# A change to a kernel

A Trainium2 kernel in Tile for eight cores. Each change is traced through the code before it is run; then its result is given, and at the end why.

## The inputs

From the reference program:

~~~python
kernel_name = 'mk_cond_resid_d2_seqx_r4_3406df'
~~~

The reference program's inputs, by name, type and shape, before any split over the cores:

~~~text
x: bfloat16 [8, 256, 512]
cond_2048: bfloat16 [8, 512]
L0_cond_W_emb: bfloat16 [512, 1024]
L0_cond_b_emb: bfloat16 [1024]
L0_cond_g_norm: bfloat16 [512]
L0_cond_W_qkv: bfloat16 [512, 1536]
L0_cond_g_q: bfloat16 [32]
L0_cond_g_k: bfloat16 [32]
L0_cond_W_out: bfloat16 [512, 512]
L1_cond_Wq: bfloat16 [16, 256, 16]
L1_cond_Wk: bfloat16 [16, 256, 16]
L1_cond_Wv: bfloat16 [16, 256, 16]
L1_cond_Wo: bfloat16 [256, 256]
~~~

## The kernel

This version passes the check below.

~~~python
from contextlib import ExitStack
from concourse import bass, mybir
from concourse.libnrt import (
    PhysicalAddress,
    get_dma_mask_from_physical,
    logical_to_physical_core_id,
)
BF = mybir.dt.bfloat16
F32 = mybir.dt.float32
ACT = mybir.ActivationFunctionType
OP = mybir.AluOpType
AX = mybir.AxisListType
ET = mybir.EngineType
CORES = 8
def input_shard_spec():
    b8 = ("core_a", "core_b", "hbm")
    return {"x": (b8, None, None), "cond_2048": (b8, None)}
def kernel(tc, ins, outs):
    nc = tc.nc
    out = outs[0]
    x, cond = ins["x"], ins["cond_2048"]
    with ExitStack() as st:
        P = st.enter_context(tc.sbuf_pool(name="sb", bufs=1))
        W = st.enter_context(tc.sbuf_pool(name="work", bufs=3))
        PS = st.enter_context(tc.psum_pool(name="ps", bufs=1))
        def big():
            return PS.tile([128, 1024], F32, name="big", tag="big", bufs=2)
        def bank(dtype=F32):
            n = 512 if dtype == F32 else 1024
            return PS.tile([128, n], dtype, name="bank", tag="bank", bufs=4)
        every = P.tile([128, CORES, 1024], BF, name="every")
        osb = P.tile([128, 2, 512], BF, name="osb")
        nc.scalar.preload_act_table_set("natural_log_exp_and_others")
        xs = P.tile([128, 2, 512], BF, name="xs")
        cst = P.tile([18, 128], BF, name="cst")
        wemb = P.tile([128, 4, 1024], BF, name="wemb")
        wqkv = P.tile([128, 4, 1536], BF, name="wqkv")
        wout = P.tile([128, 4, 512], BF, name="wout")
        w1 = P.tile([128, 2, 48], BF, name="w1")
        w1v = P.tile([128, 2, 16], BF, name="w1v")
        wo = P.tile([128, 2, 256], BF, name="wo")
        hbc = P.tile([128, 512], BF, name="hbc")
        we = ins["L0_cond_W_emb"][:, :].rearrange("(c p) n -> p c n", p=128)
        wq = ins["L0_cond_W_qkv"][:, :].rearrange("(c p) n -> p c n", p=128)
        nc.sync.dma_start(out=xs[:, 0, :], in_=x[0, 0:128, :])
        nc.scalar.dma_start(out=xs[:, 1, :], in_=x[0, 128:256, :])
        nc.sync.dma_start(out=cst[0:4, :], in_=cond[:, :].rearrange("o (c p) -> (o c) p", p=128))
        nc.sync.dma_start(out=wemb[:, 0:2, :], in_=we[:, 0:2, :])
        nc.sync.dma_start(out=wemb[:, 2:4, :], in_=we[:, 2:4, :])
        nc.scalar.dma_start(out=cst[4:8, :], in_=ins["L0_cond_g_norm"][:].rearrange("(c p) -> c p", p=128))
        nc.scalar.dma_start(out=cst[8:16, :], in_=ins["L0_cond_b_emb"][:].rearrange("(c p) -> c p", p=128))
        for i, n in enumerate(("L0_cond_g_q", "L0_cond_g_k")):
            nc.gpsimd.dma_start(out=cst[16 + i:17 + i, :].rearrange("o (r d) -> o r d", d=32),
                                in_=ins[n][:].rearrange("(o r d) -> o r d", o=1, r=1).broadcast_to([1, 4, 32]))
        nc.gpsimd.memset(w1[:], 0.0)
        nc.gpsimd.dma_start(out=hbc[:], in_=cond[:, :].broadcast_to([128, 512]))
        for hf in range(2):
            for i in range(2):
                s = slice(i * 512 + hf * 256, i * 512 + hf * 256 + 256)
                nc.sync.dma_start(out=wqkv[:, :, s], in_=wq[:, :, s])
            if hf == 0:
                nc.sync.dma_start(out=wqkv[:, :, 1024:1536], in_=wq[:, :, 1024:1536])
        nc.sync.dma_start(out=wout[:], in_=ins["L0_cond_W_out"][:, :].rearrange("(c p) n -> p c n", p=128))
        nc.sync.dma_start(out=wo[:], in_=ins["L1_cond_Wo"][:, :].rearrange("(c p) n -> p c n", p=128))
        nc.gpsimd.dma_start(out=w1[:, :, 0:16], in_=ins["L1_cond_Wq"][1, :, :].rearrange("(c p) n -> p c n", p=128))
        nc.gpsimd.dma_start(out=w1[:, :, 32:48], in_=ins["L1_cond_Wk"][1, :, :].rearrange("(c p) n -> p c n", p=128))
        nc.gpsimd.dma_start(out=w1v[:], in_=ins["L1_cond_Wv"][1, :, :].rearrange("(c p) n -> p c n", p=128))
        warm = P.tile([128, 512], BF, name="warm")
        nc.vector.memset(warm[:], 0.0)
        ident = P.tile([128, 128], BF, name="ident")
        nc.gpsimd.memset(ident[:], 0.0)
        nc.gpsimd.affine_select(out=ident[:], in_=ident[:], compare_op=OP.not_equal, fill=1.0,
                                base=0, pattern=[[-1, 128]], channel_multiplier=1)
        blk = P.tile([128, 128], BF, name="blk")
        nc.vector.memset(blk[:], 0.0)
        for r in range(4):
            nc.vector.memset(blk[32 * r:32 * r + 32, 32 * r:32 * r + 32], 1.0 / 32)
        eps = P.tile([128, 1], F32, name="eps")
        nc.vector.memset(eps[:], 1e-6)
        v = P.tile([128, 2, 16, 33], BF, name="v")
        nc.vector.memset(v[:, :, :, 32:33], 1.0)
        v1 = P.tile([128, 4, 17], BF, name="v1")
        nc.vector.memset(v1[:, :, 16:17], 1.0)
        pw = big()
        for _ in range(20):
            nc.tensor.matmul(pw[:, 0:512], warm[:, 0:128], warm[:], start=True, stop=True)
        ssq = P.tile([128, 2], F32, name="ssq")
        rstd = P.tile([128, 2], F32, name="rstd")
        lns = P.tile([128, 2], F32, name="lns")
        xn = P.tile([128, 2, 512], BF, name="xn")
        for t in range(2):
            junk = W.tile([128, 512], BF, name="junk")
            nc.scalar.activation(junk[:], xs[:, t, :], ACT.Square, accum_out=ssq[:, t:t + 1])
        nc.scalar.activation(lns[:], ssq[:], ACT.Ln, scale=1.0 / 512, bias=eps[:])
        nc.scalar.activation(rstd[:], lns[:], ACT.Exp, scale=-0.5)
        for t in range(2):
            nc.vector.tensor_scalar(xn[:, t, :], xs[:, t, :], rstd[:, t:t + 1], None, OP.mult)
        pc = bank(BF)
        nc.tensor.transpose(pc[:, 0:18], cst[:], ident[0:18, 0:18])
        cc = P.tile([128, 18], F32, name="cc")
        nc.vector.tensor_copy(cc[:], pc[:, 0:18])
        ccol = P.tile([128, 4], BF, name="ccol")
        nc.vector.tensor_copy(ccol[:], pc[:, 0:4])
        pts = []
        for h in range(2):
            pt = bank(BF)
            for i in range(2):
                c = 2 * h + i
                for t in range(2):
                    nc.tensor.transpose(pt[:, i * 256 + t * 128:i * 256 + (t + 1) * 128], xn[:, t, c * 128:(c + 1) * 128], ident[:])
            pts.append(pt)
        pm = bank()
        for c in range(8):
            for k in range(4):
                nc.tensor.matmul(pm[:, c:c + 1], wemb[:, k, c * 128:(c + 1) * 128], ccol[:, k:k + 1],
                                 start=(k == 0), stop=(k == 3))
        mod = P.tile([128, 8], F32, name="mod")
        nc.vector.tensor_tensor(mod[:], pm[:, 0:8], cc[:, 8:16], OP.add)
        amul = P.tile([128, 4], F32, name="amul")
        nc.vector.scalar_tensor_tensor(amul[:], mod[:, 0:4], 1.0, cc[:, 4:8], OP.add, OP.mult)
        xm = P.tile([128, 4, 256], BF, name="xm")
        for c in range(4):
            src = pts[c // 2][:, (c % 2) * 256:(c % 2) * 256 + 256]
            if c % 2:
                nc.scalar.activation(xm[:, c, :], src, ACT.Identity, scale=amul[:, c:c + 1], bias=mod[:, 4 + c:5 + c])
            else:
                nc.vector.tensor_scalar(xm[:, c, :], src, amul[:, c:c + 1], mod[:, 4 + c:5 + c], OP.mult, OP.add)
        for r in (32, 64, 96):
            pass
        qa = P.tile([128, 512], BF, name="qa")
        ka = P.tile([128, 512], BF, name="ka")
        nc.gpsimd.memset(qa[:], 0.0)
        nc.gpsimd.memset(ka[:], 0.0)
        for r in (32, 64, 96):
            nc.gpsimd.memset(qa[r:r + 1, :], 1.0)
        b = P.tile([128, 512], F32, name="b")
        nc.gpsimd.tensor_scalar(b[:], hbc[:], 1.0, 1e30, OP.subtract, OP.mult)
        nbm = P.tile([128, 1], F32, name="nbm")
        nc.vector.tensor_reduce(nbm[:], b[:], AX.X, OP.max, negate=True)
        nc.gpsimd.tensor_copy(ka[32:33, :], b[32:33, :])
        for r in (64, 96):
            b1 = P.tile([128, 512], BF, name=f"b1_{r}")
            nc.gpsimd.tensor_copy(b1[r:r + 1, :], b[r:r + 1, :])
            nc.gpsimd.tensor_tensor(b[r:r + 1, :], b[r:r + 1, :], b1[r:r + 1, :], OP.subtract)
            if r == 96:
                nc.gpsimd.tensor_copy(b1[r:r + 1, :], b[r:r + 1, :])
                nc.gpsimd.tensor_tensor(b[r:r + 1, :], b[r:r + 1, :], b1[r:r + 1, :], OP.subtract)
            nc.gpsimd.tensor_copy(ka[r:r + 1, :], b[r:r + 1, :])
        for c in range(4):
            d = slice(c * 128, (c + 1) * 128)
            nc.gpsimd.tensor_tensor(wout[:, c, d], wout[:, c, d], ident[:], OP.add)
        qk = P.tile([128, 4, 512], BF, name="qk")
        def do_qk(c):
            pq = bank()
            for i in range(2):
                for k in range(4):
                    nc.tensor.matmul(pq[:, i * 256:(i + 1) * 256],
                                     wqkv[:, k, i * 512 + c * 128:i * 512 + (c + 1) * 128], xm[:, k, :],
                                     start=(k == 0), stop=(k == 3))
            sq = W.tile([128, 512], BF, name="sq")
            nc.scalar.activation(sq[:], pq[:], ACT.Square)
            psq = bank()
            nc.tensor.matmul(psq[:], blk[:], sq[:], start=True, stop=True)
            ln = W.tile([128, 512], F32, name="ln")
            nc.scalar.activation(ln[:], psq[:], ACT.Ln, bias=eps[:])
            rs = W.tile([128, 512], F32, name="rs")
            nc.scalar.activation(rs[:], ln[:], ACT.Exp, scale=-0.5)
            for i in range(2):
                s = slice(i * 256, (i + 1) * 256)
                nc.vector.scalar_tensor_tensor(qk[:, c, s], pq[:, s], cc[:, 16 + i:17 + i], rs[:, s], OP.mult, OP.mult)
        def do_v(t):
            pv = bank()
            for k in range(4):
                nc.tensor.matmul(pv[:], xm[:, k, t * 128:(t + 1) * 128], wqkv[:, k, 1024:1536],
                                 start=(k == 0), stop=(k == 3))
            nc.vector.tensor_copy(v[:, t, :, 0:32], pv[:].rearrange("p (h d) -> p h d", d=32))
        o = P.tile([128, 4, 2, 128], BF, name="o")
        oT = P.tile([128, 4, 256], BF, name="oT")
        def attend(c):
            po = bank()
            pov = po[:, 0:264].rearrange("p (t h d) -> p t h d", t=2, h=4)
            for p in range(2):
                S = big()
                Sv = S[:].rearrange("p (i j q) -> p i j q", i=2, j=2)
                for j in range(2):
                    for i in range(2):
                        r = 2 * p + i
                        rr = slice(32 * r, 32 * r + 32)
                        nc.tensor.matmul(Sv[:, i, j, :], qk[rr, c, 256 + j * 128:256 + (j + 1) * 128], qk[rr, c, 0:256],
                                         start=True, stop=True)
                E = W.tile([128, 2, 2, 256], BF, name="E")
                nc.scalar.activation(E[:].rearrange("p i j q -> p (i j q)"), S[:], ACT.Exp, scale=32.0 ** -0.5)
                for i in range(2):
                    r = 2 * p + i
                    for t in range(2):
                        for j in range(2):
                            nc.tensor.matmul(pov[:, t, r, :], E[:, i, j, t * 128:(t + 1) * 128], v[:, j, 4 * c + r, :],
                                             start=(j == 0), stop=(j == 1))
            rz = W.tile([128, 2, 4, 1], F32, name="rz")
            nc.vector.reciprocal(rz[:], pov[:, :, :, 32:33])
            nc.vector.tensor_tensor(o[:, c].rearrange("p t (h d) -> p t h d", h=4), pov[:, :, :, 0:32],
                                    rz[:].broadcast_to([128, 2, 4, 32]), OP.mult)
            pt = bank(BF)
            for t in range(2):
                nc.tensor.transpose(pt[:, t * 128:(t + 1) * 128], o[:, c, t, :], ident[:])
            nc.vector.tensor_copy(oT[:, c, :], pt[:, 0:256])
        do_qk(0)
        do_v(0)
        do_v(1)
        for c in range(4):
            if c < 3:
                do_qk(c + 1)
            attend(c)
        sel = P.tile([128, 16], BF, name="sel")
        with nc.allow_low_precision("0/1 selection"):
            nc.vector.tensor_reduce(sel[:], ident[:].rearrange("p (g d) -> p d g", d=16), AX.X, OP.add)
        pwo = bank()
        for k in range(2):
            nc.tensor.matmul(pwo[0:16, 0:256], sel[:], wo[:, k, :], start=(k == 0), stop=(k == 1))
        woe = P.tile([16, 256], BF, name="woe")
        nc.vector.tensor_copy(woe[:], pwo[0:16, 0:256])
        y0 = P.tile([128, 2, 512], BF, name="y0")
        for t in range(2):
            py = bank()
            for c in range(4):
                nc.tensor.matmul(py[:], oT[:, c, t * 128:(t + 1) * 128], wout[:, c, :], start=(c == 0), stop=(c == 3))
            nc.vector.tensor_tensor(y0[:, t, :], py[:], xs[:, t, :], OP.add)
        p1 = bank()
        for t in range(2):
            nc.tensor.matmul(p1[0:48, :], w1[:, t, :], y0[:, t, :], start=(t == 0), stop=(t == 1))
        nc.vector.tensor_tensor(ka[0:16, :], p1[32:48, :], hbc[0:16, :], OP.mult)
        nc.scalar.activation(qa[0:16, :], p1[0:16, :], ACT.Copy, scale=0.25)
        pv1 = bank()
        for a in range(4):
            for t in range(2):
                nc.tensor.matmul(pv1[:, a * 16:(a + 1) * 16], y0[:, t, a * 128:(a + 1) * 128], w1v[:, t, :],
                                 start=(t == 0), stop=(t == 1))
        nc.vector.tensor_copy(v1[:, :, 0:16], pv1[:, 0:64].rearrange("p (a d) -> p a d", d=16))
        po1 = bank()
        po1v = po1[:, 0:68].rearrange("p (a d) -> p a d", d=17)
        E1 = P.tile([128, 4, 512], BF, name="E1")
        for h in range(2):
            S = big()
            for i in range(2):
                k = 2 * h + i
                nc.tensor.matmul(S[:, i * 512:(i + 1) * 512], ka[0:97, k * 128:(k + 1) * 128], qa[0:97, :], start=True, stop=True)
                nc.scalar.activation(E1[:, k, :], S[:, i * 512:(i + 1) * 512], ACT.Exp, bias=nbm[:])
        for a in range(4):
            for k in range(4):
                nc.tensor.matmul(po1v[:, a, :], E1[:, k, a * 128:(a + 1) * 128], v1[:, k, :],
                                 start=(k == 0), stop=(k == 3))
        rz1 = P.tile([128, 4, 1], F32, name="rz1")
        nc.vector.reciprocal(rz1[:], po1v[:, :, 16:17])
        rzm = P.tile([128, 4, 1], F32, name="rzm")
        nc.vector.tensor_tensor(rzm[:], rz1[:], cc[:, 0:4].rearrange("p (a o) -> p a o", o=1), OP.mult)
        hn = P.tile([128, 4, 16], BF, name="hn")
        nc.vector.tensor_tensor(hn[:], po1v[:, :, 0:16], rzm[:].broadcast_to([128, 4, 16]), OP.mult)
        pht = bank(BF)
        for a in range(4):
            nc.tensor.transpose(pht[0:16, a * 128:(a + 1) * 128], hn[:, a, :], ident[:])
        hT = P.tile([16, 512], BF, name="hT")
        nc.vector.tensor_copy(hT[:], pht[0:16, 0:512])
        for e in range(2):
            po = bank()
            nc.tensor.matmul(po[:], woe[:, e * 128:(e + 1) * 128], hT[:], start=True, stop=True)
            nc.vector.tensor_tensor(osb[:, e, :], po[:], y0[:, e, :], OP.add)
        ov = out[:, :, :].rearrange("r (c p) s -> p r c s", p=128)
        ev = every[:].rearrange("p r (c s) -> p r c s", c=2)
        with tc.collective(replica_groups=[list(range(CORES))], shared_outs=[every[:]], sems=7) as cc_:
            for arm in tc.SwitchCoreId([ET.Pool, ET.SP, ET.Activation], n=512):
                rank = arm.logical % CORES
                root = logical_to_physical_core_id(arm.logical - rank, arm.node_id_4, trn_type="TRN2")
                if rank == 0:
                    nc.sync.dma_start(out=ov[:, 0], in_=osb[:])
                    cc_.wait_entry_barrier(synchronizes=[every[:]])
                    for r in range(1, CORES):
                        src = logical_to_physical_core_id(arm.logical + r, arm.node_id_4, trn_type="TRN2")
                        m = get_dma_mask_from_physical(src, root)
                        cc_.wait_inc(cc_.sems[r - 1], bin(m).count("1"), acquire=[every[:, r, :]])
                        eng = nc.sync if r % 2 else nc.scalar
                        eng.dma_start(out=ov[:, r], in_=ev[:, r])
                else:
                    pa = PhysicalAddress.from_phys(root, node_id=arm.node_id_4)
                    m = get_dma_mask_from_physical(arm.pa.phys, root)
                    cc_.remote_dma(every[:, rank, :], osb[:].rearrange("p c s -> p (c s)"),
                                   remote_sem=cc_.sems[rank - 1],
                                   pid=pa.pnc, routing_id=pa.rid, dma_engine_mask=m)
~~~

## The check

Each version is built for the chip and then run in the instruction-level simulator with its race detector on. The run must end, and the outputs must be finite and agree with the reference within bounds. A version can fail by a data race, a semaphore race, a deadlock, NaN or inf, wrong values, a read of memory that it has not written, or a refusal by the build. The simulator fills memory that was never written with NaN and refuses most reads of bytes that still belong to an earlier tile. Tile gives a tile its slot at its first write; tiles of one tag take their slots in the order in which the code first writes them, while other ready work may be reordered; a deadlock over slots is found when the kernel is built. The race detector takes semaphore waits and drains, with what follows from them, as order. Queue order serves between TensorE's matmuls and transposes, except in the row-tile case below; on another engine it does not order a compute instruction's write after an earlier compute instruction's read, whatever the distance. It also counts as data races, when nothing orders them, two engines on one PSUM bank and 32-partition quadrant, reads included; two matmuls from different row tiles of one tiling mode into one bank and quadrant; and two Pool instructions in which different Q7 cores both read or both write the same 16 partitions, the cores being counted from each operand's start partition. A wait on an engine's compute instruction covers its earlier compute instructions. Most reads of SBUF or PSUM bytes last written under another tensor's name are refused, padding included.

## Change 1, to the kernel above

~~~diff
--- before.py
+++ after.py
@@ -25,14 +25,20 @@
         PS = st.enter_context(tc.psum_pool(name="ps", bufs=1))
         def big():
             return PS.tile([128, 1024], F32, name="big", tag="big", bufs=2)
-        def bank(dtype=F32):
+        def pair(dtype=F32):
             n = 512 if dtype == F32 else 1024
-            return PS.tile([128, n], dtype, name="bank", tag="bank", bufs=4)
+            return PS.tile([128, n], dtype, name="pair", tag="pair", bufs=2)
+        def av():
+            return PS.tile([128, 512], F32, name="av", tag="av", bufs=1)
+        def mix(dtype=F32):
+            n = 512 if dtype == F32 else 1024
+            return PS.tile([128, n], dtype, name="mix", tag="mix", bufs=1)
         every = P.tile([128, CORES, 1024], BF, name="every")
         osb = P.tile([128, 2, 512], BF, name="osb")
         nc.scalar.preload_act_table_set("natural_log_exp_and_others")
         xs = P.tile([128, 2, 512], BF, name="xs")
-        cst = P.tile([18, 128], BF, name="cst")
+        cst = P.tile([16, 128], BF, name="cst")
+        cg = P.tile([2, 128], BF, name="cg")
         wemb = P.tile([128, 4, 1024], BF, name="wemb")
         wqkv = P.tile([128, 4, 1536], BF, name="wqkv")
         wout = P.tile([128, 4, 512], BF, name="wout")
@@ -40,20 +46,19 @@
         w1v = P.tile([128, 2, 16], BF, name="w1v")
         wo = P.tile([128, 2, 256], BF, name="wo")
         hbc = P.tile([128, 512], BF, name="hbc")
+        ident = P.tile([128, 128], BF, name="ident")
         we = ins["L0_cond_W_emb"][:, :].rearrange("(c p) n -> p c n", p=128)
         wq = ins["L0_cond_W_qkv"][:, :].rearrange("(c p) n -> p c n", p=128)
+        nc.gpsimd.memset(ident[:], 0.0)
+        nc.gpsimd.affine_select(out=ident[:], in_=ident[:], compare_op=OP.not_equal, fill=1.0,
+                                base=0, pattern=[[-1, 128]], channel_multiplier=1)
         nc.sync.dma_start(out=xs[:, 0, :], in_=x[0, 0:128, :])
         nc.scalar.dma_start(out=xs[:, 1, :], in_=x[0, 128:256, :])
         nc.sync.dma_start(out=cst[0:4, :], in_=cond[:, :].rearrange("o (c p) -> (o c) p", p=128))
-        nc.sync.dma_start(out=wemb[:, 0:2, :], in_=we[:, 0:2, :])
-        nc.sync.dma_start(out=wemb[:, 2:4, :], in_=we[:, 2:4, :])
         nc.scalar.dma_start(out=cst[4:8, :], in_=ins["L0_cond_g_norm"][:].rearrange("(c p) -> c p", p=128))
         nc.scalar.dma_start(out=cst[8:16, :], in_=ins["L0_cond_b_emb"][:].rearrange("(c p) -> c p", p=128))
-        for i, n in enumerate(("L0_cond_g_q", "L0_cond_g_k")):
-            nc.gpsimd.dma_start(out=cst[16 + i:17 + i, :].rearrange("o (r d) -> o r d", d=32),
-                                in_=ins[n][:].rearrange("(o r d) -> o r d", o=1, r=1).broadcast_to([1, 4, 32]))
-        nc.gpsimd.memset(w1[:], 0.0)
-        nc.gpsimd.dma_start(out=hbc[:], in_=cond[:, :].broadcast_to([128, 512]))
+        for k in range(4):
+            nc.sync.dma_start(out=wemb[:, k, :], in_=we[:, k, :])
         for hf in range(2):
             for i in range(2):
                 s = slice(i * 512 + hf * 256, i * 512 + hf * 256 + 256)
@@ -62,21 +67,22 @@
                 nc.sync.dma_start(out=wqkv[:, :, 1024:1536], in_=wq[:, :, 1024:1536])
         nc.sync.dma_start(out=wout[:], in_=ins["L0_cond_W_out"][:, :].rearrange("(c p) n -> p c n", p=128))
         nc.sync.dma_start(out=wo[:], in_=ins["L1_cond_Wo"][:, :].rearrange("(c p) n -> p c n", p=128))
+        for i, n in enumerate(("L0_cond_g_q", "L0_cond_g_k")):
+            nc.gpsimd.dma_start(out=cg[i:i + 1, :].rearrange("o (r d) -> o r d", d=32),
+                                in_=ins[n][:].rearrange("(o r d) -> o r d", o=1, r=1).broadcast_to([1, 4, 32]))
+        nc.gpsimd.dma_start(out=hbc[:], in_=cond[:, :].broadcast_to([128, 512]))
+        nc.gpsimd.memset(w1[:], 0.0)
         nc.gpsimd.dma_start(out=w1[:, :, 0:16], in_=ins["L1_cond_Wq"][1, :, :].rearrange("(c p) n -> p c n", p=128))
         nc.gpsimd.dma_start(out=w1[:, :, 32:48], in_=ins["L1_cond_Wk"][1, :, :].rearrange("(c p) n -> p c n", p=128))
         nc.gpsimd.dma_start(out=w1v[:], in_=ins["L1_cond_Wv"][1, :, :].rearrange("(c p) n -> p c n", p=128))
         warm = P.tile([128, 512], BF, name="warm")
         nc.vector.memset(warm[:], 0.0)
-        ident = P.tile([128, 128], BF, name="ident")
-        nc.gpsimd.memset(ident[:], 0.0)
-        nc.gpsimd.affine_select(out=ident[:], in_=ident[:], compare_op=OP.not_equal, fill=1.0,
-                                base=0, pattern=[[-1, 128]], channel_multiplier=1)
-        blk = P.tile([128, 128], BF, name="blk")
-        nc.vector.memset(blk[:], 0.0)
-        for r in range(4):
-            nc.vector.memset(blk[32 * r:32 * r + 32, 32 * r:32 * r + 32], 1.0 / 32)
         eps = P.tile([128, 1], F32, name="eps")
         nc.vector.memset(eps[:], 1e-6)
+        hsel = P.tile([128, 4], BF, name="hsel")
+        nc.vector.memset(hsel[:], 0.0)
+        for r in range(4):
+            nc.vector.memset(hsel[32 * r:32 * r + 32, r:r + 1], 1.0 / 32)
         v = P.tile([128, 2, 16, 33], BF, name="v")
         nc.vector.memset(v[:, :, :, 32:33], 1.0)
         v1 = P.tile([128, 4, 17], BF, name="v1")
@@ -95,29 +101,36 @@
         nc.scalar.activation(rstd[:], lns[:], ACT.Exp, scale=-0.5)
         for t in range(2):
             nc.vector.tensor_scalar(xn[:, t, :], xs[:, t, :], rstd[:, t:t + 1], None, OP.mult)
-        pc = bank(BF)
-        nc.tensor.transpose(pc[:, 0:18], cst[:], ident[0:18, 0:18])
-        cc = P.tile([128, 18], F32, name="cc")
-        nc.vector.tensor_copy(cc[:], pc[:, 0:18])
+        pc = mix(BF)
+        nc.tensor.transpose(pc[:, 0:16], cst[:], ident[0:16, 0:16])
+        cc = P.tile([128, 16], F32, name="cc")
+        nc.vector.tensor_copy(cc[:], pc[:, 0:16])
         ccol = P.tile([128, 4], BF, name="ccol")
         nc.vector.tensor_copy(ccol[:], pc[:, 0:4])
         pts = []
         for h in range(2):
-            pt = bank(BF)
+            pt = pair(BF)
             for i in range(2):
                 c = 2 * h + i
                 for t in range(2):
                     nc.tensor.transpose(pt[:, i * 256 + t * 128:i * 256 + (t + 1) * 128], xn[:, t, c * 128:(c + 1) * 128], ident[:])
             pts.append(pt)
-        pm = bank()
-        for c in range(8):
-            for k in range(4):
-                nc.tensor.matmul(pm[:, c:c + 1], wemb[:, k, c * 128:(c + 1) * 128], ccol[:, k:k + 1],
-                                 start=(k == 0), stop=(k == 3))
+        pm = av()
+        for k in range(4):
+            for c in range(8):
+                nc.tensor.matmul(pm[:, 4 * c + k:4 * c + k + 1], wemb[:, k, c * 128:(c + 1) * 128], ccol[:, k:k + 1],
+                                 start=True, stop=True)
         mod = P.tile([128, 8], F32, name="mod")
-        nc.vector.tensor_tensor(mod[:], pm[:, 0:8], cc[:, 8:16], OP.add)
+        nc.vector.tensor_reduce(mod[:], pm[:, 0:32].rearrange("p (c k) -> p c k", k=4), AX.X, OP.add)
+        nc.vector.tensor_tensor(mod[:], mod[:], cc[:, 8:16], OP.add)
         amul = P.tile([128, 4], F32, name="amul")
         nc.vector.scalar_tensor_tensor(amul[:], mod[:, 0:4], 1.0, cc[:, 4:8], OP.add, OP.mult)
+        pg = mix(BF)
+        nc.tensor.transpose(pg[:, 0:2], cg[:], ident[0:2, 0:2])
+        gcol = P.tile([128, 2], F32, name="gcol")
+        nc.vector.tensor_copy(gcol[:], pg[:, 0:2])
+        gg = P.tile([128, 1], F32, name="gg")
+        nc.vector.tensor_tensor(gg[:], gcol[:, 0:1], gcol[:, 1:2], OP.mult)
         xm = P.tile([128, 4, 256], BF, name="xm")
         for c in range(4):
             src = pts[c // 2][:, (c % 2) * 256:(c % 2) * 256 + 256]
@@ -125,8 +138,6 @@
                 nc.scalar.activation(xm[:, c, :], src, ACT.Identity, scale=amul[:, c:c + 1], bias=mod[:, 4 + c:5 + c])
             else:
                 nc.vector.tensor_scalar(xm[:, c, :], src, amul[:, c:c + 1], mod[:, 4 + c:5 + c], OP.mult, OP.add)
-        for r in (32, 64, 96):
-            pass
         qa = P.tile([128, 512], BF, name="qa")
         ka = P.tile([128, 512], BF, name="ka")
         nc.gpsimd.memset(qa[:], 0.0)
@@ -149,9 +160,17 @@
         for c in range(4):
             d = slice(c * 128, (c + 1) * 128)
             nc.gpsimd.tensor_tensor(wout[:, c, d], wout[:, c, d], ident[:], OP.add)
+        sel = P.tile([128, 16], BF, name="sel")
+        with nc.allow_low_precision("0/1 selection"):
+            nc.vector.tensor_reduce(sel[:], ident[:].rearrange("p (g d) -> p d g", d=16), AX.X, OP.add)
+        woe = P.tile([16, 256], BF, name="woe")
         qk = P.tile([128, 4, 512], BF, name="qk")
-        def do_qk(c):
-            pq = bank()
+        o = P.tile([128, 4, 2, 128], BF, name="o")
+        oT = P.tile([128, 4, 256], BF, name="oT")
+        y0 = P.tile([128, 2, 512], BF, name="y0")
+        live = {}
+        def project(c):
+            pq = pair()
             for i in range(2):
                 for k in range(4):
                     nc.tensor.matmul(pq[:, i * 256:(i + 1) * 256],
@@ -159,84 +178,135 @@
                                      start=(k == 0), stop=(k == 3))
             sq = W.tile([128, 512], BF, name="sq")
             nc.scalar.activation(sq[:], pq[:], ACT.Square)
-            psq = bank()
-            nc.tensor.matmul(psq[:], blk[:], sq[:], start=True, stop=True)
-            ln = W.tile([128, 512], F32, name="ln")
-            nc.scalar.activation(ln[:], psq[:], ACT.Ln, bias=eps[:])
-            rs = W.tile([128, 512], F32, name="rs")
-            nc.scalar.activation(rs[:], ln[:], ACT.Exp, scale=-0.5)
-            for i in range(2):
-                s = slice(i * 256, (i + 1) * 256)
-                nc.vector.scalar_tensor_tensor(qk[:, c, s], pq[:, s], cc[:, 16 + i:17 + i], rs[:, s], OP.mult, OP.mult)
-        def do_v(t):
-            pv = bank()
+            raw = W.tile([128, 512], F32, name="raw")
+            nc.vector.tensor_scalar(raw[:, 0:256], pq[:, 0:256], gg[:], None, OP.mult)
+            nc.vector.tensor_copy(raw[:, 256:512], pq[:, 256:512])
+            live[c] = sq, raw
+        def stats(c):
+            sq, raw = live[c]
+            pss = mix()
+            for t in range(4):
+                nc.tensor.matmul(pss[:, t * 4:(t + 1) * 4], sq[:, t * 128:(t + 1) * 128], hsel[:], start=True, stop=True)
+            rs = W.tile([128, 16], F32, name="rs")
+            nc.scalar.activation(rs[:], pss[:, 0:16], ACT.Ln, bias=eps[:])
+            nc.scalar.activation(rs[:], rs[:], ACT.Exp, scale=-0.5)
+            hi = W.tile([128, 4, 4, 1], BF, name="hi")
+            lo = W.tile([128, 4, 4, 1], BF, name="lo")
+            rv = rs[:].rearrange("p (t h o) -> p t h o", t=4, o=1)
+            nc.vector.tensor_copy(hi[:], rv)
+            nc.vector.tensor_tensor(lo[:], rv, hi[:], OP.subtract)
+            live[c] = hi, lo, raw
+        def normalize(c):
+            hi, lo, raw = live[c]
+            pr = pair()
+            for t in range(4):
+                for n, part in enumerate((hi, lo)):
+                    nc.tensor.matmul(pr[:, t * 128:(t + 1) * 128], part[:, t].broadcast_to([128, 4, 32]), ident[:],
+                                     start=(n == 0), stop=(n == 1))
+            nc.vector.tensor_tensor(qk[:, c, :], raw[:], pr[:], OP.mult)
+        def values(t):
+            pv = pair()
             for k in range(4):
                 nc.tensor.matmul(pv[:], xm[:, k, t * 128:(t + 1) * 128], wqkv[:, k, 1024:1536],
                                  start=(k == 0), stop=(k == 3))
-            nc.vector.tensor_copy(v[:, t, :, 0:32], pv[:].rearrange("p (h d) -> p h d", d=32))
-        o = P.tile([128, 4, 2, 128], BF, name="o")
-        oT = P.tile([128, 4, 256], BF, name="oT")
-        def attend(c):
-            po = bank()
-            pov = po[:, 0:264].rearrange("p (t h d) -> p t h d", t=2, h=4)
-            for p in range(2):
-                S = big()
-                Sv = S[:].rearrange("p (i j q) -> p i j q", i=2, j=2)
-                for j in range(2):
-                    for i in range(2):
-                        r = 2 * p + i
-                        rr = slice(32 * r, 32 * r + 32)
-                        nc.tensor.matmul(Sv[:, i, j, :], qk[rr, c, 256 + j * 128:256 + (j + 1) * 128], qk[rr, c, 0:256],
-                                         start=True, stop=True)
-                E = W.tile([128, 2, 2, 256], BF, name="E")
-                nc.scalar.activation(E[:].rearrange("p i j q -> p (i j q)"), S[:], ACT.Exp, scale=32.0 ** -0.5)
+            nc.scalar.copy(v[:, t, :, 0:32], pv[:].rearrange("p (h d) -> p h d", d=32))
+        def scores(c, p):
+            S = big()
+            Sv = S[:].rearrange("p (i j q) -> p i j q", i=2, j=2)
+            for j in range(2):
                 for i in range(2):
                     r = 2 * p + i
-                    for t in range(2):
-                        for j in range(2):
-                            nc.tensor.matmul(pov[:, t, r, :], E[:, i, j, t * 128:(t + 1) * 128], v[:, j, 4 * c + r, :],
-                                             start=(j == 0), stop=(j == 1))
-            rz = W.tile([128, 2, 4, 1], F32, name="rz")
-            nc.vector.reciprocal(rz[:], pov[:, :, :, 32:33])
-            nc.vector.tensor_tensor(o[:, c].rearrange("p t (h d) -> p t h d", h=4), pov[:, :, :, 0:32],
-                                    rz[:].broadcast_to([128, 2, 4, 32]), OP.mult)
-            pt = bank(BF)
+                    rr = slice(32 * r, 32 * r + 32)
+                    nc.tensor.matmul(Sv[:, i, j, :], qk[rr, c, 256 + j * 128:256 + (j + 1) * 128], qk[rr, c, 0:256],
+                                     start=True, stop=True)
+            E = W.tile([128, 2, 2, 256], BF, name="E")
+            nc.scalar.activation(E[:].rearrange("p i j q -> p (i j q)"), S[:], ACT.Exp, scale=32.0 ** -0.5)
+            live["E", c, p] = E
+        def weigh(c, p):
+            E = live["E", c, p]
+            if p == 0:
+                live["o", c] = av()
+            pov = live["o", c][:, 0:264].rearrange("p (t h d) -> p t h d", t=2, h=4)
+            for i in range(2):
+                r = 2 * p + i
+                for t in range(2):
+                    for j in range(2):
+                        nc.tensor.matmul(pov[:, t, r, :], E[:, i, j, t * 128:(t + 1) * 128], v[:, j, 4 * c + r, :],
+                                         start=(j == 0), stop=(j == 1))
+            if p == 1:
+                rz = W.tile([128, 2, 4, 1], F32, name="rz")
+                nc.vector.reciprocal(rz[:], pov[:, :, :, 32:33])
+                nc.vector.tensor_tensor(o[:, c].rearrange("p t (h d) -> p t h d", h=4), pov[:, :, :, 0:32],
+                                        rz[:].broadcast_to([128, 2, 4, 32]), OP.mult)
+        def turn(c):
+            pt = mix(BF)
             for t in range(2):
                 nc.tensor.transpose(pt[:, t * 128:(t + 1) * 128], o[:, c, t, :], ident[:])
             nc.vector.tensor_copy(oT[:, c, :], pt[:, 0:256])
-        do_qk(0)
-        do_v(0)
-        do_v(1)
-        for c in range(4):
-            if c < 3:
-                do_qk(c + 1)
-            attend(c)
-        sel = P.tile([128, 16], BF, name="sel")
-        with nc.allow_low_precision("0/1 selection"):
-            nc.vector.tensor_reduce(sel[:], ident[:].rearrange("p (g d) -> p d g", d=16), AX.X, OP.add)
-        pwo = bank()
-        for k in range(2):
-            nc.tensor.matmul(pwo[0:16, 0:256], sel[:], wo[:, k, :], start=(k == 0), stop=(k == 1))
-        woe = P.tile([16, 256], BF, name="woe")
-        nc.vector.tensor_copy(woe[:], pwo[0:16, 0:256])
-        y0 = P.tile([128, 2, 512], BF, name="y0")
-        for t in range(2):
-            py = bank()
-            for c in range(4):
-                nc.tensor.matmul(py[:], oT[:, c, t * 128:(t + 1) * 128], wout[:, c, :], start=(c == 0), stop=(c == 3))
-            nc.vector.tensor_tensor(y0[:, t, :], py[:], xs[:, t, :], OP.add)
-        p1 = bank()
+        def out_project(c):
+            if c == 0:
+                live["y"] = [pair(), pair()]
+                for t in range(2):
+                    nc.tensor.matmul(live["y"][t][:], ident[:], xs[:, t, :], start=True, stop=False)
+            for t in range(2):
+                nc.tensor.matmul(live["y"][t][:], oT[:, c, t * 128:(t + 1) * 128], wout[:, c, :], start=False, stop=(c == 3))
+        with tc.manual_schedule(engines={ET.PE, ET.Activation, ET.DVE}):
+            project(0)
+            project(1)
+            stats(0)
+            values(0)
+            normalize(0)
+            stats(1)
+            values(1)
+            normalize(1)
+            scores(0, 0)
+            project(2)
+            scores(0, 1)
+            stats(2)
+            weigh(0, 0)
+            scores(1, 0)
+            normalize(2)
+            weigh(0, 1)
+            project(3)
+            scores(1, 1)
+            stats(3)
+            weigh(1, 0)
+            turn(0)
+            normalize(3)
+            scores(2, 0)
+            weigh(1, 1)
+            scores(2, 1)
+            out_project(0)
+            weigh(2, 0)
+            turn(1)
+            scores(3, 0)
+            weigh(2, 1)
+            out_project(1)
+            scores(3, 1)
+            pwo = mix()
+            for k in range(2):
+                nc.tensor.matmul(pwo[0:16, 0:256], sel[:], wo[:, k, :], start=(k == 0), stop=(k == 1))
+            nc.vector.tensor_copy(woe[:], pwo[0:16, 0:256])
+            weigh(3, 0)
+            turn(2)
+            out_project(2)
+            weigh(3, 1)
+            turn(3)
+            out_project(3)
+            nc.scalar.copy(y0[:, 0, :], live["y"][0][:])
+            nc.vector.tensor_copy(y0[:, 1, :], live["y"][1][:])
+        p1 = mix()
         for t in range(2):
             nc.tensor.matmul(p1[0:48, :], w1[:, t, :], y0[:, t, :], start=(t == 0), stop=(t == 1))
         nc.vector.tensor_tensor(ka[0:16, :], p1[32:48, :], hbc[0:16, :], OP.mult)
         nc.scalar.activation(qa[0:16, :], p1[0:16, :], ACT.Copy, scale=0.25)
-        pv1 = bank()
+        pv1 = pair()
         for a in range(4):
             for t in range(2):
                 nc.tensor.matmul(pv1[:, a * 16:(a + 1) * 16], y0[:, t, a * 128:(a + 1) * 128], w1v[:, t, :],
                                  start=(t == 0), stop=(t == 1))
         nc.vector.tensor_copy(v1[:, :, 0:16], pv1[:, 0:64].rearrange("p (a d) -> p a d", d=16))
-        po1 = bank()
+        po1 = av()
         po1v = po1[:, 0:68].rearrange("p (a d) -> p a d", d=17)
         E1 = P.tile([128, 4, 512], BF, name="E1")
         for h in range(2):
@@ -255,13 +325,13 @@
         nc.vector.tensor_tensor(rzm[:], rz1[:], cc[:, 0:4].rearrange("p (a o) -> p a o", o=1), OP.mult)
         hn = P.tile([128, 4, 16], BF, name="hn")
         nc.vector.tensor_tensor(hn[:], po1v[:, :, 0:16], rzm[:].broadcast_to([128, 4, 16]), OP.mult)
-        pht = bank(BF)
+        pht = mix(BF)
         for a in range(4):
             nc.tensor.transpose(pht[0:16, a * 128:(a + 1) * 128], hn[:, a, :], ident[:])
         hT = P.tile([16, 512], BF, name="hT")
         nc.vector.tensor_copy(hT[:], pht[0:16, 0:512])
         for e in range(2):
-            po = bank()
+            po = pair()
             nc.tensor.matmul(po[:], woe[:, e * 128:(e + 1) * 128], hT[:], start=True, stop=True)
             nc.vector.tensor_tensor(osb[:, e, :], po[:], y0[:, e, :], OP.add)
         ov = out[:, :, :].rearrange("r (c p) s -> p r c s", p=128)
~~~

### Trace

1. The diff, in order.
   - PSUM tags: `bank` (4) becomes `pair` (2), `av` (1), `mix` (1). `big` is unchanged.
   - `cst` shrinks to 16 rows; new `cg` [2, 128]. `ident` moves up, Pool DMAs and the `w1` memset are reordered, and `wemb` is loaded in four DMAs.
   - `blk` goes; `hsel` [128, 4] comes.
   - `pc` has 16 columns; `pm` has 32 separate columns and a reduce; `pg`, `gcol`, `gg` are new.
   - `do_qk` is split into `project`, `stats`, `normalize`; `do_v` becomes `values`; `attend` becomes `scores`, `weigh`, `turn`.
   - `out_project` accumulates in two held `pair` tiles, seeded with `xs`.
   - `tc.manual_schedule` wraps the order. The tail uses the new tags.

2. PSUM room. `big` takes 2 x 2 banks, `pair` 2, `av` 1, `mix` 1, for a total of 8. A bf16 tile of 1024 elements is 2048 bytes, one bank. It fits exactly.

3. `cst` and `cg`. Rows 0:4, 4:8 and 8:16 of `cst` are all written by DMA, and rows 0 and 1 of `cg` by the loop with `cg[i:i + 1, :]`. The transposes have K=16 and K=2, both starting at partition 0, so both use the same row position. Output widths 16 and 2 are even, so the two-slot transpose write lands aligned. No surviving line reads `cc[:, 16...]`; `rzm` uses 0:4, `mod` 8:16, `amul` 4:8. Sound.

4. `pm`. For k=0, c=0 the column is 0; k=1, c=3 gives 13; k=3, c=7 gives 31. Each matmul is its own `start=True, stop=True` group. Could a later start destroy an earlier column? By the Trainium skill's PSUM page, `first_mm` clears bits and not data, and nothing accumulates here. The reduce over k of `4*c+k` gives c=0..7, fp32, and the bias is added in place with Tile ordering the two DVE operations. Closed.

5. `mix` turnover before the block. `pc` is read by `cc` and `ccol`, then `pg` is written and read by `gcol`, then `pss` of `stats(0)`. `pg` depends on `cg` DMAs only, so no later instruction holds the slot.

6. `pair` order. The sequence is pts0, pts1, pq0, pq1, pv0, pr0, pv1, pr1, pq2, pr2, pq3, pr3, y0, y1.
   - pq0 needs pts0 released: its readers are the `xm` writes for c=0,1, before the block.
   - pv0 needs pq0: read by `sq` and `raw` inside `project(0)`.
   - pr0 needs pq1: read in `project(1)`.
   - y0 needs pq3 and y1 needs pr3: `normalize(3)` precedes `out_project(0)`.
   - After y0 and y1 take both slots, does any `pair()` come before their copies? The remaining calls are `weigh`, `turn`, `scores`, `out_project` for c=1..3 (its `pair()` calls are under `if c == 0`) and `pwo = mix()`. None does. `pv1` follows the `y0` copies. Not a deadlock.

7. `av` order. pm, then `weigh(0,0)` allocates and `weigh(0,1)` reads out; `weigh(1,0)` comes later, likewise 2 and 3. Each p=1 call precedes the next p=0 call. `po1` follows `weigh(3,1)`. Closed.

8. `mix` in the block: stats 0,1,2,3, turn 0, turn 1, pwo, turn 2, turn 3, then p1 and pht. Each tile's only reader (ACT Ln or DVE copy) is in the same function or on the next line, ahead of the next writer.

9. Work tiles, three slots each. E: after `scores(0,0)` and `scores(0,1)`, `weigh(0,0)` comes; `scores(1,0)` takes the third. `scores(1,1)` is the fourth and reuses E(0,0), already consumed. At `scores(3,1)` the live ones are (3,0) and itself. `raw`: the fourth, `project(3)`, reuses raw(0), read in `normalize(0)`. `sq` is consumed by `stats`; `project(3)` comes after `stats(0)`. All waits point backwards in the three ordered streams.

10. Data order. `normalize(c)` precedes `scores(c,0)` for c=0..3. `values(0)` and `values(1)` precede `weigh(0,0)`. `turn(0)` follows `weigh(0,1)`, `turn(1)` follows `weigh(1,1)`, `turn(2)` follows `weigh(2,1)`, and each `out_project(c)` follows `turn(c)`. Dictionary keys exist before each use.

11. Norm arithmetic. `sq[:, t*128:...]` as stationary with `hsel` gives tokens on partitions and mean square of head r in column 4t+r, with weight 1/32. `rs` is its inverse root. `part[:, t].broadcast_to([128, 4, 32])` is a 128-column stationary, column m holding head m//32; times `ident` the output at [m, n] is the value for token n. hi plus lo carries nearly fp32 precision. Groups for t run one after another, each complete before the next start, so the shared bank is safe. The stride-0 stationary starts at partition 0 with dim 0 stepping one row; the later dims are element steps, which the operand encoding allows. `gg` = g_q*g_k on the q half only gives the same dot products, since each channel's product carries both gains.

12. ACT and DVE on one bank. `sq` (ACT) and `raw` (DVE) both read pq. Could they collide? Both are accesses to one tile from two engines, and Tile serializes any same-bank pair of two engines within a tensor; the manual order fixes position, not waits. The `y0` copies read two different banks. Not a conflict.

13. Row tiles. `Sv[:, i, j, :]` puts i in its own bank, while r=2p+i is the row tile; one bank receives one row tile per S. Reuse of an S slot waits for the Exp, itself after those matmuls. Closed.

14. `out_project`. Each y bank gets one `start=True` from `ident` and `xs`, then four accumulating matmuls; no other tile shares its bank, so bits stay set. The sum equals the old `py + xs`, and `wout` still contains the added identity. `y0` halves come from `scalar.copy` and `tensor_copy` into bf16 SBUF.

15. Other operands. Every DVE operation takes at most one PSUM tensor: `qk` uses raw with pr, `mod` uses SBUF after the reduce. All engine writes into PSUM are TensorE's. Pool operations touch SBUF only. The `w1` memset still precedes its two DMAs. SBUF loses fp32 `ln` and large `rs` and gains `raw`, so it does not grow materially.

16. Weighing. No wait points forward, every byte read has a writer, and the arithmetic agrees. The riskiest new access is the held y pair across `turn`, `scores` and `pwo`; it is closed by `pwo = mix()` and by `pv1` coming after both copies. A smaller doubt is the builder's view of the broadcast stationary. The forecast is a pass.

Verdict before the run: it passes the check (chance of passing: 82 in 100).

### Result

The version was refused by the build.

~~~text
AssertionError: matmul: the stationary operand (lhsT) lowers to [[16, 128], [1, 4], [0, 32]], which must be a [K, M] pattern with exactly one free dimension (got 3 dims including the partition dim); slice or rearrange lhsT so its free dims merge (the compiler back end: "RHS AP can only have one free dimension")
~~~

## Trying a fix

Step 11 reached this operand and let it through because its later dims are element steps; the message asks for more. In `normalize`, `part[:, t].broadcast_to([128, 4, 32])` lowers to partition pair `[16, 128]` (a row of 4 x 4 x 1 elements), then `[1, 4]` for the heads and `[0, 32]` for the repeat. Steps 1 and 0 cannot merge into one dim, so the stationary operand has two free dims where one is allowed. The new `normalize` set this off, for `hi` and `lo` alike. One repair is to supply 128 real columns per t. Writing the repeats into `hi` and `lo` in `stats` does so: the VectorE lines there accept a broadcast input, as the `rz` line already does, and the transposing matmuls with `ident` stay. No other printed stationary operand uses a broadcast.

~~~diff
--- before.py
+++ after.py
@@ -191,7 +191,7 @@
             nc.scalar.activation(rs[:], pss[:, 0:16], ACT.Ln, bias=eps[:])
             nc.scalar.activation(rs[:], rs[:], ACT.Exp, scale=-0.5)
-            hi = W.tile([128, 4, 4, 1], BF, name="hi")
-            lo = W.tile([128, 4, 4, 1], BF, name="lo")
-            rv = rs[:].rearrange("p (t h o) -> p t h o", t=4, o=1)
+            hi = W.tile([128, 4, 4, 32], BF, name="hi")
+            lo = W.tile([128, 4, 4, 32], BF, name="lo")
+            rv = rs[:].rearrange("p (t h o) -> p t h o", t=4, o=1).broadcast_to([128, 4, 4, 32])
             nc.vector.tensor_copy(hi[:], rv)
             nc.vector.tensor_tensor(lo[:], rv, hi[:], OP.subtract)
@@ -202,5 +202,5 @@
             for t in range(4):
                 for n, part in enumerate((hi, lo)):
-                    nc.tensor.matmul(pr[:, t * 128:(t + 1) * 128], part[:, t].broadcast_to([128, 4, 32]), ident[:],
+                    nc.tensor.matmul(pr[:, t * 128:(t + 1) * 128], part[:, t].rearrange("p h d -> p (h d)"), ident[:],
                                      start=(n == 0), stop=(n == 1))
             nc.vector.tensor_tensor(qk[:, c, :], raw[:], pr[:], OP.mult)
~~~

Each `part[:, t]` is now 4 x 32 contiguous elements, which merge into one free dim of 128 with step 1; column m still holds head m // 32, so the product is unchanged. `hi` and `lo` grow to 1024 bytes per partition each, about 6 KiB over three slots, well within SBUF. Slot turnover and PSUM use stay as traced. The risk is a second fault behind the refusal, in the manual order or the numbers, since the build stopped before either was tested. Chance of passing: 80 in 100.

The patched version passed the check.

The run confirms that the widened `hi` and `lo` are accepted and that the manual order and the numbers hold in the simulator; nothing ran on a chip. The patch cures the fault for the check: each stationary operand now has one free dim. It adds no order and gives up the compact `hi` and `lo`, whose two DVE lines now write 512 elements per partition instead of 16. No printed line elsewhere needs the same repair.

## Why change 1 failed

The rule that decides comes from the message: a matmul's lhsT must be a [K, M] pattern with exactly one free dimension, whatever the encoding of a general operand allows. Two free dims that each hold more than one element merge only if the outer step equals the inner step times the inner count; here the outer step is 1 and the product is 0 times 32, which is 0. Before the change the stationary operand of the statistics matmul was `blk[:]`, 128 contiguous columns, and no stationary operand was a broadcast.

On a chip. The build refuses this version, so no program exists and nothing reaches a chip.

The trace in hindsight. Step 11 went wrong. It wrote that for the stride-0 stationary "the later dims are element steps, which the operand encoding allows". The Trainium skill's SBUF page does describe a general operand as a start address with several step and count pairs, but that was taken as enough for lhsT without asking what a weight load accepts. Its TensorE page times that load by a single column count. The printed shapes alone show that the head dim and the repeat cannot merge. The old kernel's stationary operands, such as `blk[:]` and `wemb[:, k, c * 128:(c + 1) * 128]`, each have one free dim, so this form was new.

Step 16 did name "the builder's view of the broadcast stationary" as a smaller doubt, but ranked the held y pair as riskier and left the doubt unresolved. Step 10's list of normalisations before scores stands. Step 8 is inexact on `p1`, which has two readers, the DVE multiply into `ka` and the ACT copy into `qa`; both come before `pht`, so its conclusion on the slot is unaffected, and this played no part in the refusal. Step 5 is inexact too: the transpose into `pg` reads `ident` as well as `cg`, and it waits for the readers of `pc`; all of these come earlier, so its conclusion holds. Step 11 also overstates the precision of `hi` plus `lo`: two bf16 values carry about 16 significant bits against 24 in fp32, which the check's bounds accepted in the patched version.

To carry over. When a matmul's lhsT becomes a broadcast or multi-dim view, write its pattern as step and count pairs and check that all free dims merge into one; a repeat of each element (step 1, then step 0) does not merge.
